# A change to a kernel

A Trainium2 kernel in raw Bass. Each change is traced through the code before it is run; then its result is given, and at the end why.

## The inputs

The reference program's inputs, by name, type and shape:

~~~text
x: float32 [8, 512, 2048]
ctx_4096: float32 [8, 512, 2048]
g_xattn: float32 [1]
g_ffn: float32 [1]
L0_ffn_W_base: float32 [2048, 2048]
L0_ffn_b_base: float32 [2048]
L0_ffn_W_gate: float32 [8, 2048]
L0_ffn_W_thr: float32 [2048]
L0_ffn_b_thr: float32 [1]
L0_ffn_A_w: float32 [8, 16, 2048]
L0_ffn_B_w: float32 [8, 2048, 16]
~~~

## The kernel

This version passes the check below. Parts that the changes do not touch are left out, as marked.

~~~python
import concourse.bass as bass
from concourse import mybir
from contextlib import ExitStack
import numpy as np
B, L, D = 8, 512, 2048
C = 512
HALF = L // 2
TT = L // 128
NCH = D // C
STEPS = B * NCH
CT = C // 128
TOPK = int(2 * np.log(L))
EPS = 1e-5
ROWS = B * L // 128
E, R = 8, 16
KD = D // 128
NG = E * R + E + 1
# ... lines 18 to 20 left out
ER, EI, EIZ, ERZM, ERZP, OR, OI = range(7)
FWD = 7 * 2 * 128
INV = 4 * HALF
TABLE = FWD + INV + 128
# ... lines 25 to 39 left out
def newton(dve, step, done, sqrt_done, sqrt_n, var, std, tmp, mean, scale, bias, factor):
    ALU = mybir.AluOpType
    dve.wait_ge(sqrt_done, sqrt_n)
    dve.reciprocal(scale[:, :], std[:, :]).then_inc(step, 1)
    dve.wait_ge(step, done + 1)
    dve.tensor_tensor(tmp[:, :], scale[:, :], scale[:, :], ALU.mult).then_inc(step, 1)
    dve.wait_ge(step, done + 2)
    dve.tensor_tensor(tmp[:, :], tmp[:, :], var[:, :], ALU.mult).then_inc(step, 1)
    dve.wait_ge(step, done + 3)
    dve.tensor_scalar(tmp[:, :], tmp[:, :], -0.5 * factor, 1.5 * factor, ALU.mult, ALU.add).then_inc(step, 1)
    dve.wait_ge(step, done + 4)
    dve.tensor_tensor(scale[:, :], scale[:, :], tmp[:, :], ALU.mult).then_inc(step, 1)
    dve.wait_ge(step, done + 5)
    dve.scalar_tensor_tensor(out=bias[:, :], in0=mean, scalar=-1.0, in1=scale[:, :],
                             op0=ALU.mult, op1=ALU.mult).then_inc(step, 1)
def flamingo_kernel(nc, x, ctx_v, g_xattn, g_ffn, w_base, b_base, w_gate, w_thr, b_thr, a_w, b_w,
                    tables, out):
    f32, f16 = mybir.dt.float32, mybir.dt.float16
    ALU, ACT, AX = mybir.AluOpType, mybir.ActivationFunctionType, mybir.AxisListType
    ds = bass.ds
    x2 = nc.dram_tensor("x2_scratch", (B, L, D), f32, kind="Internal").ap()
    x_t = x.rearrange("b (k p) c -> b p k c", p=128)
    v_t = ctx_v.rearrange("b (k p) c -> b p k c", p=128)
    x2_t = x2.rearrange("b (k p) c -> b p k c", p=128)
    x_rows = x.rearrange("b (k p) c -> (b k) p c", p=128)
    x2_rows = x2.rearrange("b (k p) c -> (b k) p c", p=128)
    out_rows = out.rearrange("b (k p) c -> (b k) p c", p=128)
    whole = ExitStack()
    with whole:
        def sem(name):
            return whole.enter_context(nc.semaphore(name))
# ... lines 71 to 123 stand in the diff
            table = sb("table", [128, FWD + INV])
            fwd = table[:, 0:FWD].rearrange("p (a j g) -> p a j g", a=7, j=2)
            inv = table[:, FWD:FWD + INV].rearrange("p (a q) -> p a q", a=4)
            xt = sb("xt", [128, 2, TT, C])
            qf = sb("qf", [128, TT, C])
            vt = sb("vt", [128, 2, TT, C])
# ... lines 130 to 134 left out
            prod_b = sb("prod_b", [128, 4, C])
            halves = sb("halves", [128, CT, C])
            corr = sb("corr", [128, CT, C])
            top = sb("top", [128, CT, 16])
            neg_max, w_sum, w_inv = sb("neg_max", [128, CT]), sb("w_sum", [128, CT]), sb("w_inv", [128, CT])
            w_time = sb("w_time", [128, TT, C])
# ... lines 141 to 155 stand in the diff
            corr_ready, top_ready, exp_made, w_made, w_scaled = (sem("corr_ready"), sem("top_ready"), sem("exp_made"),
                                                                 sem("w_made"), sem("w_scaled"))
            w_turned, w_copied, wspec_made, wspec_copied = (sem("w_turned"), sem("w_copied"), sem("wspec_made"),
                                                            sem("wspec_copied"))
            term_made, term_added, dc_added, out_made, out_used = (sem("term_made"), sem("term_added"), sem("dc_added"),
# ... lines 161 to 179 stand in the diff
            Q_TABLES = [ER, EIZ, ERZM, OR, OI]
            @block.sync
            def _(sp):
                def load_v(i, par):
                    if least(i) >= 2:
                        sp.wait_ge(v_made, 8 * (i - 1))
                    b, c = i // NCH, (i % NCH) * C
                    sp.nop(nofuse=True)
                    sp.dma_start(vt[:, par, :, :], v_t[b, :, :, ds(c, C)]).then_inc(v_loaded[par], 16)
                    sp.dma_start(v_last[:, par, :], ctx_v[b, L - 1:L, ds(c, C)].to_broadcast([128, C]))\
                      .then_inc(v_loaded[par], 16)
                def load_x(i, par):
                    if least(i) >= 2:
                        sp.wait_ge(q_folded, 4 * (i - 1))
# ... lines 194 to 228 stand in the diff
                    for n in range(8):
                        if n < 4:
                            if least(i) >= 1:
# ... lines 232 to 239 left out
                        for j in range(2):
                            rhs = vt[:, par, 2 + j, :] if n < 4 else kf[:, j + (2 if tab >= OR else 0), :]
                            mm = pe.matmul(back[n % 4][:, :], fwd[:, tab, j, :], rhs, start=(j == 0), stop=(j == 1))
                        mm.then_inc(v_made, 1)
                def q_spectra(i):
                    for n in range(5):
# ... lines 246 to 256 left out
                        for j in range(2):
                            mm = pe.matmul(front[n % 3][:, :], fwd[:, tab, j, :], qf[:, j + (2 if tab >= OR else 0), :],
                                           start=(j == 0), stop=(j == 1))
                        mm.then_inc(q_made, 1)
                def turn_w(c):
                    for j in range(TT):
# ... lines 263 to 266 left out
                        for ct in range(CT):
                            if j == 0:
                                pe.wait_ge(w_scaled, 4 * c + ct + 1)
                            mm = pe.transpose(back[j][:, ct * 128:(ct + 1) * 128], corr[:, ct, j * 128:(j + 1) * 128],
                                              ident[:, :])
                        mm.then_inc(w_turned, 1)
                def w_spectra(c):
                    for k in range(10):
# ... lines 275 to 283 left out
                        for j in range(2):
                            mm = pe.matmul(front[(5 + k) % 3][:, :], fwd[:, tab, j, :], w_time[:, 2 * y + j, :],
                                           start=(j == 0), stop=(j == 1))
                        mm.then_inc(wspec_made, 1)
                def correlate(i):
                    pe.wait_ge(prod_made, 2 * (i + 1))
                    for ct in range(CT):
# ... lines 291 to 294 left out
                        for o in range(2):
                            for k in range(2):
                                slot = o + 2 * k
                                mm = pe.matmul(back[ct][:, o * HALF:(o + 1) * HALF],
                                               prod_a[:, slot, ct * 128:(ct + 1) * 128], inv[:, slot, :],
                                               start=(k == 0), stop=(k == 1))
                        mm.then_inc(corr_made, 1)
                def out_tiles(c):
                    for j in range(TT):
# ... lines 304 to 309 left out
                        if j == 0:
                            pe.wait_ge(dc_added, 3 * c + 2)
                        if j == 2:
                            pe.wait_ge(dc_added, 3 * c + 3)
                        h, p = OUT_ORDER[j] // 2, OUT_ORDER[j] % 2
                        for slot in range(4):
                            mm = pe.matmul(back[j][:, :], inv[:, slot, p * 128:(p + 1) * 128], spec_o[:, h, slot, :],
                                           start=(slot == 0), stop=(slot == 3))
                        mm.then_inc(out_made, 1)
# ... lines 319 to 325 stand in the diff
                        turn_w(i - 1)
                        w_spectra(i - 1)
                    if most(i) < STEPS:
                        correlate(i)
                    if most(i) + 1 < STEPS:
                        v_spectra(i + 1, 1 - par)
                    if least(i) >= 1:
                        out_tiles(i - 1)
                steps(pe, step)
            @block.scalar
# ... lines 336 to 345 stand in the diff
                    for n in range(8):
                        act.wait_ge(v_made, 8 * i + n + 1)
                        to = (spec_v1 if n < 4 else spec_v)[:, par, n % 4, :]
                        act.activation(to, back[n % 4][:, :], ACT.Copy).then_inc(v_copied, 1)
                def copy_w(c):
                    if least(c) >= 1:
                        act.wait_ge(wspec_made, 10 * c)
                    for j in range(TT):
                        act.wait_ge(w_turned, 4 * c + j + 1)
                        act.activation(w_time[:, j, :], back[j][:, :], ACT.Copy).then_inc(w_copied, 1)
# ... lines 356 to 362 left out
                def copy_halves(i):
                    if least(i) >= 1:
                        act.wait_ge(w_made, 4 * i)
                    for ct in range(CT):
                        act.wait_ge(corr_made, 4 * i + ct + 1)
                        act.activation(halves[:, ct, :], back[ct][:, :], ACT.Copy).then_inc(halves_copied, 1)
                def weigh(i):
                    act.wait_ge(top_ready, 1 + 4 * i)
                    for ct in range(CT):
                        act.activation(halves[:, ct, :], corr[:, ct, :], ACT.Exp, bias=neg_max[:, ct:ct + 1])\
                           .then_inc(exp_made, 1)
                    act.wait_ge(top_ready, 4 * (i + 1))
# ... lines 375 to 386 stand in the diff
                        normalise(i + 1, 1 - par)
                        copy_v(i + 1, 1 - par)
                    if most(i) < STEPS:
                        weigh(i)
                steps(act, step)
            @block.vector
            def _(dve):
# ... lines 394 to 428 left out
                def top_k(i):
# ... lines 430 to 432 left out
                    for ct in range(CT):
                        e, o = halves[:, ct, 0:HALF], halves[:, ct, HALF:C]
                        dve.wait_ge(halves_copied, 4 * i + ct + 1)
                        dve.tensor_tensor(corr[:, ct, 0:HALF], e, o, ALU.add).then_inc(corr_ready, 1)
                        dve.tensor_tensor(corr[:, ct, HALF:C], e, o, ALU.subtract).then_inc(corr_ready, 1)
                    base = 20 * i
                    for ct in range(CT):
                        dve.wait_ge(corr_ready, base + 2 * ct + 2)
                        dve.nop(nofuse=True)
                        dve.max(top[:, ct, 0:8], corr[:, ct, :]).then_inc(corr_ready, 1)
                    dve.wait_ge(corr_ready, base + 12)
                    dve.tensor_scalar(neg_max[:, :], top[:, :, 0], -1.0, None, ALU.mult).then_inc(top_ready, 1)
# ... lines 445 to 447 left out
                    for ct in range(CT):
                        dve.wait_ge(corr_ready, base + 12 + ct + 1)
                        dve.nop(nofuse=True)
                        dve.max(top[:, ct, 8:16], prod_b[:, ct, :]).then_inc(corr_ready, 1)
                    for ct in range(CT):
                        dve.wait_ge(corr_ready, base + 16 + ct + 1)
                        dve.wait_ge(exp_made, 4 * i + ct + 1)
                        dve.scalar_tensor_tensor(out=corr[:, ct, :], in0=corr[:, ct, :], scalar=top[:, ct, TOPK - 1:TOPK],
                                                 in1=halves[:, ct, :], op0=ALU.is_ge, op1=ALU.mult,
# ... lines 457 to 484 stand in the diff
                def prepare_v(i, par):
                    pool.wait_ge(v_loaded[par], 32 * (i // 2 + 1))
                    if least(i) >= 1:
# ... lines 488 to 492 left out
                    for j in range(4):
                        pool.tensor_tensor(kf[:, j, :], vt[:, par, j % 2, :], vt[:, par, 2 + j % 2, :],
                                           ALU.add if j < 2 else ALU.subtract).then_inc(k_folded, 1)
                def fold_q(i, par):
                    if least(i) >= 1:
                        pool.wait_ge(q_made, 5 * i)
                    pool.wait_ge(x_normed, 4 * (i + 1))
                    for j in range(4):
                        pool.tensor_tensor(qf[:, j, :], xt[:, par, j % 2, :], xt[:, par, 2 + j % 2, :],
                                           ALU.add if j < 2 else ALU.subtract).then_inc(q_folded, 1)
                def sum_qk(i):
                    pool.wait_ge(q_used, 5 * (i + 1))
                    pool.tensor_tensor(prod_a[:, 0:2, :], prod_a[:, 0:2, :], prod_b[:, 0:2, :], ALU.add)\
# ... lines 506 to 518 stand in the diff
                        pool.wait_ge(term_made, 12 * c + made)
                        if own:
                            pool.wait_ge(term_added, 8 * c + own)
                        pool.tensor_tensor(to, to, term[:, t % 3], sign).then_inc(term_added, 1)
                        if t in (1, 7):
                            if t == 1:
# ... lines 525 to 542 stand in the diff
        with ExitStack() as s:
            def sb(name, shape, dt=f32):
                return s.enter_context(nc.sbuf_tensor(name, shape, dt))
            w_hi, w_lo = sb("w_hi", [128, KD, D], f16), sb("w_lo", [128, KD, D], f16)
            ag_hi, ag_lo = sb("ag_hi", [128, KD, NG], f16), sb("ag_lo", [128, KD, NG], f16)
# ... lines 548 to 554 stand in the diff
            var, std, tmp = sb("var2", [128, ROWS]), sb("std2", [128, ROWS]), sb("tmp2", [128, ROWS])
            thr_b, out_gate = sb("thr_b", [128, 1]), sb("out_gate", [128, 1])
            logit = sb("logit", [128, NG])
            lmax, esum, erec, wsum, wzero = (sb(n, [128, 1]) for n in ("lmax", "esum", "erec", "wsum", "wzero"))
            thr = sb("thr", [128, 1])
            gate = sb("gate", [128, E])
            hw = sb("hw", [128, E * R])
            hwt_hi, hwt_lo = sb("hwt_hi", [128, 128], f16), sb("hwt_lo", [128, 128], f16)
            row_loaded = [sem("wrow_loaded0"), sem("wrow_loaded1")]
            small_loaded, b_loaded = sem("small_loaded"), sem("b_loaded")
            wt_made, wt_hi, wt_lo = sem("wt_made"), sem("wt_hi"), sem("wt_lo")
            ln2_step, ln2_sqrt, bias_ready = sem("ln2_step"), sem("ln2_sqrt"), sem("bias_ready")
# ... lines 567 to 579 left out
            with nc.Block() as block:
                @block.sync
                def _(sp):
                    sp.dma_start(bias[:, :], b_base.rearrange("(a n) -> a n", a=1).to_broadcast([128, D])).then_inc(small_loaded, 16)
                    sp.dma_start(thr_b[:, :], b_thr.to_broadcast([128, 1])).then_inc(small_loaded, 16)
                    b_view = norm[:, :].rearrange("p (n e r) -> p n e r", e=E, r=R)
                    for e in range(E):
                        sp.dma_start(b_view[:, :, e, :], b_w[e].rearrange("(n p) r -> p n r", p=128)).then_inc(b_loaded, 16)
                    for n in range(JOBS):
                        if n >= 2:
                            sp.wait_ge(wt_made, 4 * (n - 1))
                        if n < NW:
                            sp.dma_start(row[:, n % 2, :], w_base[n * 128:(n + 1) * 128, :]).then_inc(row_loaded[n % 2], 16)
                        elif n == NW:
                            sp.dma_start(row[:, n % 2, :], a_w.rearrange("e r d -> (e r) d")).then_inc(row_loaded[n % 2], 16)
                        else:
                            sp.dma_start(row[0:E, n % 2, :], w_gate).then_inc(row_loaded[n % 2], 16)
                            sp.dma_start(row[E:E + 1, n % 2, :], w_thr.rearrange("(a n) -> a n", a=1)).then_inc(row_loaded[n % 2], 16)
                @block.tensor
                def _(pe):
                    for n in range(JOBS):
                        pe.wait_ge(row_loaded[n % 2], 16 * (n // 2 + 1) + (16 if n == JOBS - 1 else 0))
                        rows = 128 if n <= NW else E + 1
                        for q in range(4):
# ... lines 604 to 607 left out
                            for k in range(4):
                                d = (4 * q + k) * 128
                                mm = pe.transpose(view[:, k, :], row[0:rows, n % 2, d:d + 128], ident[0:rows, 0:rows])
                            mm.then_inc(wt_made, 1)
                    pe.wait_ge(b_loaded, 16 * E)
                    for q in range(4):
# ... lines 614 to 616 left out
                        for k in range(4):
                            mm = pe.transpose(bank[g % 8][:, k * 128:(k + 1) * 128], norm[:, (4 * q + k) * 128:(4 * q + k + 1) * 128],
# ... lines 619 to 621 left out
                def _(act):
                    for g in range(4 * JOBS + 4):
                        act.wait_ge(wt_made, g + 1)
                        if g < 4 * JOBS:
                            to, view = weight_target(g // 4, g % 4, 0), weight_bank(g // 4, g % 4)
                        else:
                            q = g - 4 * JOBS
                            to, view = b_hi[:, q * 512:(q + 1) * 512], bank[g % 8][:, :]
                        act.activation(to, view, ACT.Copy, scale=W_SCALE).then_inc(wt_hi, 1)
                    act.wait_ge(ln2_step, 1)
                    act.activation(std[:, :], var[:, :], ACT.Sqrt).then_inc(ln2_sqrt, 1)
                @block.vector
                def _(dve):
# ... lines 635 to 648 left out
                    dve.tensor_scalar(var[:, :], mv[:, :, 1], EPS, None, ALU.add).then_inc(ln2_step, 1)
                    newton(dve, ln2_step, 1, ln2_sqrt, 1, var, std, tmp, mv[:, :, 0], ln2_scale, ln2_bias, N_SCALE)
                    dve.wait_ge(small_loaded, 32)
                    dve.tensor_scalar(bias[:, :], bias[:, :], gates[:, 1:2], None, ALU.mult).then_inc(bias_ready, 1)
                    dve.tensor_scalar(out_gate[:, :], gates[:, 1:2], DESCALE, None, ALU.mult).then_inc(bias_ready, 1)
                    dve.tensor_scalar(thr_b[:, :], thr_b[:, :], -1.0, None, ALU.mult).then_inc(bias_ready, 1)
            x2_loaded = [sem("x2_loaded0"), sem("x2_loaded1")]
            out_stored = [sem("out_stored0"), sem("out_stored1")]
            normed, turned, nt_hi_made, nt_lo_made = sem("normed"), sem("turned"), sem("nt_hi_made"), sem("nt_lo_made")
# ... lines 658 to 663 stand in the diff
            FLOOP = (2, ROWS - 2)
            def fleast(i):
                return i if isinstance(i, int) else FLOOP[0]
            def fmost(i):
                return i if isinstance(i, int) else FLOOP[1] - 1
# ... lines 669 to 676 left out
            with nc.Block() as block:
                @block.sync
                def _(sp):
                    def load(i, par):
                        if fleast(i) >= 2:
                            sp.wait_ge(out_stored[par], 16 * (i // 2))
                        sp.nop(nofuse=True)
                        sp.dma_start(row[:, par, :], x2_rows[i]).then_inc(x2_loaded[par], 16)
                    def step(i, par):
                        if fmost(i) + 1 < ROWS:
                            load(i + 1, 1 - par)
                        sp.wait_ge(out_ready, 4 * (i + 1))
                        sp.nop(nofuse=True)
                        sp.dma_start(out_rows[i], row[:, par, :]).then_inc(out_stored[par], 16)
                    load(0, 0)
                    tiles(sp, step)
                    for par in range(2):
                        sp.wait_ge(out_stored[par], 16 * ROWS // 2)
                @block.tensor
                def _(pe):
                    def turn(i):
                        pe.wait_ge(normed, i + 1)
                        for q in range(4):
                            if q >= 2 or fleast(i) >= 1:
                                pe.wait_ge(nt_hi_made, 4 * i + q - 1)
                                pe.wait_ge(nt_lo_made, 4 * i + q - 1)
                            for k in range(4):
# ... lines 704 to 733 stand in the diff
                            cols = slice(o * 512, (o + 1) * 512)
                            pe.matmul(dense[o][:, :], hwt_hi[:, :], b_hi[:, cols], start=False, stop=False)
                            pe.matmul(dense[o][:, :], hwt_hi[:, :], b_lo[:, cols], start=False, stop=False)
# ... lines 737 to 746 stand in the diff
                @block.scalar
                def _(act):
                    def normalise(i, par):
                        act.wait_ge(x2_loaded[par], 16 * (i // 2 + 1))
                        if fleast(i) >= 1:
# ... lines 752 to 763 stand in the diff
                        if fleast(i) >= 1:
                            act.wait_ge(gate_step, GATE_OPS * i)
                        act.activation(logit[:, :], logit_bank[:, 0:NG], ACT.Copy, scale=DESCALE)\
# ... lines 767 to 773 left out
                    def hw_hi(i):
                        if fleast(i) >= 1:
                            act.wait_ge(dense_made, 4 * i)
                        act.wait_ge(hw_turned, i + 1)
                        act.activation(hwt_hi[:, :], hw_bank[:, 0:128], ACT.Copy).then_inc(hwt_hi_made, 1)
                    def step(i, par):
# ... lines 780 to 800 stand in the diff
                        def chain(op):
                            op.then_inc(gate_step, 1)
# ... lines 803 to 823 left out
                    def hw_lo(i):
                        if fleast(i) >= 1:
                            dve.wait_ge(dense_made, 4 * i)
                        dve.wait_ge(hwt_hi_made, i + 1)
                        dve.tensor_tensor(hwt_lo[:, :], hw_bank[:, 0:128], hwt_hi[:, :], ALU.subtract).then_inc(hwt_lo_made, 1)
                    def finish(i, par):
                        dve.wait_ge(bias_added, i + 1)
                        for o in range(4):
                            cols = slice(o * 512, (o + 1) * 512)
                            dve.wait_ge(dense_made, 4 * i + o + 1)
                            dve.scalar_tensor_tensor(out=row[:, par, cols], in0=dense[o][:, :], scalar=out_gate[:, :],
# ... lines 835 to 845 stand in the diff
                    def step(i, par):
                        pool.wait_ge(normed, i + 1)
                        pool.tensor_tensor(row[:, par, :], row[:, par, :], bias[:, :], ALU.add).then_inc(bias_added, 1)
                    pool.wait_ge(bias_ready, 3)
                    tiles(pool, step)
# ... lines 851 to 865 left out
~~~

## The check

Each version is built for the chip and then run in the instruction-level simulator with its race detector on. The run must end, and the outputs must be finite and agree with the reference within bounds. A version can fail by a data race, a semaphore race, a deadlock, NaN or inf, wrong values, a read of memory that it has not written, or a refusal by the build. The simulator fills memory that was never written with NaN and refuses most reads of bytes that still belong to an earlier tile.

## Change 1, to the kernel above

~~~diff
--- before.py
+++ after.py
@@ -71,53 +71,11 @@
         def keep(name, shape, dt=f32):
             return whole.enter_context(nc.sbuf_tensor(name, shape, dt))
         ident = keep("ident", [128, 128])
-        ln1_scale, ln1_bias = keep("ln1_scale", [128, ROWS]), keep("ln1_bias", [128, ROWS])
+        gates_raw = keep("gates_raw", [128, 2])
         x2_stats = keep("x2_stats", [128, ROWS, NCH, 6])
         gates = keep("gates", [128, 2])
         bank = [whole.enter_context(nc.psum_tensor(f"bank{n}", [128, 512], f32)) for n in range(8)]
         ident_loaded, gates_loaded, gates_ready = sem("ident_loaded"), sem("gates_loaded"), sem("gates_ready")
-        NB0 = 4
-        with ExitStack() as s:
-            xrow = s.enter_context(nc.sbuf_tensor("xrow", [128, NB0, D], f32))
-            stats = s.enter_context(nc.sbuf_tensor("stats", [128, ROWS, NCH, 6], f32))
-            mv = s.enter_context(nc.sbuf_tensor("mv", [128, ROWS, 2], f32))
-            var, std, tmp = (s.enter_context(nc.sbuf_tensor(n, [128, ROWS], f32)) for n in ("var", "std", "tmp"))
-            row_loaded = [sem(f"row_loaded{n}") for n in range(NB0)]
-            row_used, ln1_step, ln1_sqrt = sem("row_used"), sem("ln1_step"), sem("ln1_sqrt")
-            block = s.enter_context(nc.Block())
-            @block.sync
-            def _(sp):
-                sp.dma_start(ident[:, :], tables[:, FWD + INV:TABLE]).then_inc(ident_loaded, 16)
-                sp.dma_start(gates[:, 0:1], g_xattn.to_broadcast([128, 1])).then_inc(gates_loaded, 16)
-                sp.dma_start(gates[:, 1:2], g_ffn.to_broadcast([128, 1])).then_inc(gates_loaded, 16)
-                for n in range(NB0):
-                    sp.dma_start(xrow[:, n, :], x_rows[n]).then_inc(row_loaded[n], 16)
-                with sp.Fori(1, ROWS // NB0) as m:
-                    for n in range(NB0):
-                        sp.wait_ge(row_used, (m - 1) * NB0 + n + 1)
-                        sp.nop(nofuse=True)
-                        sp.dma_start(xrow[:, n, :], x_rows[m * NB0 + n]).then_inc(row_loaded[n], 16)
-            @block.scalar
-            def _(act):
-                act.wait_ge(gates_loaded, 32)
-                act.activation(gates[:, :], gates[:, :], ACT.Tanh).then_inc(gates_ready, 1)
-                act.wait_ge(ln1_step, 1)
-                act.activation(std[:, :], var[:, :], ACT.Sqrt).then_inc(ln1_sqrt, 1)
-            @block.vector
-            def _(dve):
-                with dve.Fori(0, ROWS // NB0) as m:
-                    for n in range(NB0):
-                        dve.wait_ge(row_loaded[n], 16 * (m + 1))
-                        for q in range(NCH):
-                            op = dve.bn_stats(stats[:, m * NB0 + n, q, :], xrow[:, n, q * C:(q + 1) * C])
-                        op.then_inc(row_used, 1)
-                dve.wait_ge(row_used, ROWS)
-                for r in range(ROWS):
-                    op = dve.bn_aggr(mv[:, r, :], stats[:, r, :, :].rearrange("p a b -> p (a b)"))
-                op.then_inc(row_used, 1)
-                dve.wait_ge(row_used, ROWS + 1)
-                dve.tensor_scalar(var[:, :], mv[:, :, 1], EPS, None, ALU.add).then_inc(ln1_step, 1)
-                newton(dve, ln1_step, 1, ln1_sqrt, 1, var, std, tmp, mv[:, :, 0], ln1_scale, ln1_bias, 1.0)
         with ExitStack() as s:
             def sb(name, shape, dt=f32):
                 return s.enter_context(nc.sbuf_tensor(name, shape, dt))
@@ -141,15 +99,21 @@
             spec_w = sb("spec_w", [128, 2, 5, C])
             spec_o = sb("spec_o", [128, 2, 4, C])
             term = sb("term", [128, 3, 2, C])
-            xres = sb("xres", [128, 2, TT, C])
-            v_dc = sb("v_dc", [1, 2, C])
+            xres = sb("xres", [128, TT, C])
+            xstat = sb("xstat", [128, TT, C])
+            x_stats = sb("x_stats", [128, TT, NCH, 6])
+            mv, var, std, tmp = sb("mv", [128, TT, 2]), sb("var", [128, TT]), sb("std", [128, TT]), sb("tmp", [128, TT])
+            ln1_scale, ln1_bias = sb("ln1_scale", [128, TT]), sb("ln1_bias", [128, TT])
+            v_dc = sb("v_dc", [1, C])
             dc_factor = sb("dc_factor", [1, 128])
             front, back = bank[0:3], bank[3:7]
             table_loaded, dc_factor_set = sem("table_loaded"), sem("dc_factor_set")
             x_loaded = [sem("x_loaded0"), sem("x_loaded1")]
             v_loaded = [sem("v_loaded0"), sem("v_loaded1")]
-            res_loaded = [sem("res_loaded0"), sem("res_loaded1")]
-            x2_stored = [sem("x2_stored0"), sem("x2_stored1")]
+            res_loaded, dc_loaded, x2_stored = sem("res_loaded"), sem("dc_loaded"), sem("x2_stored")
+            xstat_loaded, xstat_used = sem("xstat_loaded"), sem("xstat_used")
+            ln1_var, ln1_sqrt, ln1_ready = sem("ln1_var"), sem("ln1_sqrt"), sem("ln1_ready")
+            mv_made, ln1_step = sem("mv_made"), sem("ln1_step")
             x_normed, q_folded, v_shifted, k_folded = sem("x_normed"), sem("q_folded"), sem("v_shifted"), sem("k_folded")
             q_made, q_used, v_made, v_copied = sem("q_made"), sem("q_used"), sem("v_made"), sem("v_copied")
             prod_made, corr_made, halves_copied = sem("prod_made"), sem("corr_made"), sem("halves_copied")
@@ -161,19 +125,19 @@
                                                                    sem("out_made"), sem("out_used"))
             x2_reduced = sem("x2_reduced")
             block = s.enter_context(nc.Block())
-            LOOP = (2, STEPS - 2)
+            LOOP, TURN = (2, STEPS - 2), NCH
             def least(i):
                 return i if isinstance(i, int) else LOOP[0]
             def most(i):
                 return i if isinstance(i, int) else LOOP[1] - 1
-            def steps(eng, step, after=None):
+            def steps(eng, step):
                 for i in range(LOOP[0]):
-                    step(i, i % 2)
-                with eng.Fori(0, (LOOP[1] - LOOP[0]) // 2) as m:
-                    for u in range(2):
-                        step(2 * m + (LOOP[0] + u), u)
+                    step(i, i % 2, i % NCH)
+                with eng.Fori(0, (LOOP[1] - LOOP[0]) // TURN) as m:
+                    for u in range(LOOP[0], LOOP[0] + TURN):
+                        step(TURN * m + u, u % 2, u % NCH)
                 for i in range(LOOP[1], STEPS + 1):
-                    step(i, i % 2)
+                    step(i, i % 2, i % NCH)
             OUT_ORDER = [2, 3, 0, 1]
             W_TABLES = [ER, ERZP, OR, EIZ, OI]
             V_TABLES = [ER, OR, EI, OI]
@@ -194,35 +158,48 @@
                     b, c = i // NCH, (i % NCH) * C
                     sp.nop(nofuse=True)
                     sp.dma_start(xt[:, par, :, :], x_t[b, :, :, ds(c, C)]).then_inc(x_loaded[par], 16)
-                def load_res(i, par):
-                    if least(i) >= 2:
-                        sp.wait_ge(x2_stored[par], 16 * (i // 2))
-                        sp.nop(nofuse=True)
-                        sp.wait_ge(dc_added, 3 * (i - 1))
+                def load_res(i):
+                    if least(i) >= 1:
+                        sp.wait_ge(x2_stored, 16 * i)
                     b, c = i // NCH, (i % NCH) * C
                     sp.nop(nofuse=True)
-                    sp.dma_start(xres[:, par, :, :], x_t[b, :, :, ds(c, C)]).then_inc(res_loaded[par], 16)
-                    sp.dma_start(v_dc[:, par, :], ctx_v[b, L - 1:L, ds(c, C)]).then_inc(res_loaded[par], 16)
-                def store(i, par):
+                    sp.dma_start(xres[:, :, :], x_t[b, :, :, ds(c, C)]).then_inc(res_loaded, 16)
+                    sp.dma_start(v_dc[:, :], ctx_v[b, L - 1:L, ds(c, C)]).then_inc(dc_loaded, 16)
+                def store(i):
                     sp.wait_ge(x2_reduced, 4 * (i + 1))
                     b, c = i // NCH, (i % NCH) * C
                     sp.nop(nofuse=True)
-                    sp.dma_start(x2_t[b, :, :, ds(c, C)], xres[:, par, :, :]).then_inc(x2_stored[par], 16)
+                    sp.dma_start(x2_t[b, :, :, ds(c, C)], xres[:, :, :]).then_inc(x2_stored, 16)
                 sp.dma_start(table[:, :], tables[:, 0:FWD + INV]).then_inc(table_loaded, 16)
-                for i in range(2):
-                    load_v(i, i)
-                    load_x(i, i)
-                def step(i, par):
-                    if most(i) < STEPS:
-                        load_res(i, par)
+                def load_stats(n):
+                    if least(n) >= 1:
+                        sp.wait_ge(xstat_used, n)
+                    sp.nop(nofuse=True)
+                    b, c = n // NCH, (n % NCH) * C
+                    sp.dma_start(xstat[:, :, :], x_t[b, :, :, ds(c, C)]).then_inc(xstat_loaded, 16)
+                load_stats(0)
+                load_v(0, 0)
+                load_x(0, 0)
+                for n in range(1, NCH):
+                    load_stats(n)
+                sp.dma_start(ident[:, :], tables[:, FWD + INV:TABLE]).then_inc(ident_loaded, 16)
+                sp.dma_start(gates_raw[:, 0:1], g_xattn.to_broadcast([128, 1])).then_inc(gates_loaded, 16)
+                sp.dma_start(gates_raw[:, 1:2], g_ffn.to_broadcast([128, 1])).then_inc(gates_loaded, 16)
+                load_v(1, 1)
+                load_x(1, 1)
+                load_stats(NCH)
+                def step(i, par, phase):
+                    if least(i) >= 1:
+                        load_res(i - 1)
                     if most(i) + 2 < STEPS:
                         load_v(i + 2, par)
                         load_x(i + 2, par)
-                    if least(i) >= 1:
-                        store(i - 1, 1 - par)
+                    if most(i) + NCH + 1 < STEPS:
+                        load_stats(i + NCH + 1)
+                    if least(i) >= 1:
+                        store(i - 1)
                 steps(sp, step)
-                for par in range(2):
-                    sp.wait_ge(x2_stored[par], 16 * STEPS // 2)
+                sp.wait_ge(x2_stored, 16 * STEPS)
             @block.tensor
             def _(pe):
                 def v_spectra(i, par):
@@ -319,7 +296,7 @@
                 pe.wait_ge(table_loaded, 16)
                 pe.wait_ge(ident_loaded, 16)
                 v_spectra(0, 0)
-                def step(i, par):
+                def step(i, par, phase):
                     if most(i) < STEPS:
                         q_spectra(i)
                     if least(i) >= 1:
@@ -336,10 +313,10 @@
             def _(act):
                 def normalise(i, par):
                     act.wait_ge(x_loaded[par], 16 * (i // 2 + 1))
+                    act.wait_ge(ln1_ready, i // NCH + 1)
                     for t in range(TT):
-                        row = (i // NCH) * TT + t
-                        act.activation(xt[:, par, t, :], xt[:, par, t, :], ACT.Identity, bias=ln1_bias[:, ds(row, 1)],
-                                       scale=ln1_scale[:, ds(row, 1)]).then_inc(x_normed, 1)
+                        act.activation(xt[:, par, t, :], xt[:, par, t, :], ACT.Identity, bias=ln1_bias[:, t:t + 1],
+                                       scale=ln1_scale[:, t:t + 1]).then_inc(x_normed, 1)
                 def copy_v(i, par):
                     if least(i) >= 2:
                         act.wait_ge(term_made, 12 * (i - 1))
@@ -375,12 +352,20 @@
                     for ct in range(CT):
                         act.activation(corr[:, ct, :], corr[:, ct, :], ACT.Copy, scale=w_inv[:, ct:ct + 1])\
                            .then_inc(w_scaled, 1)
+                def deviation(b):
+                    act.wait_ge(ln1_var, b + 1)
+                    act.activation(std[:, :], var[:, :], ACT.Sqrt).then_inc(ln1_sqrt, 1)
+                act.wait_ge(gates_loaded, 32)
+                act.activation(gates[:, :], gates_raw[:, :], ACT.Tanh).then_inc(gates_ready, 1)
+                deviation(0)
                 normalise(0, 0)
                 copy_v(0, 0)
-                def step(i, par):
+                def step(i, par, phase):
                     if least(i) >= 1:
                         copy_w(i - 1)
                         copy_wspec(i - 1)
+                    if phase == NCH - 2 and most(i) + NCH < STEPS:
+                        deviation(i // NCH + 1)
                     if most(i) < STEPS:
                         copy_halves(i)
                     if most(i) + 1 < STEPS:
@@ -457,28 +442,57 @@
                                                  accum_out=w_sum[:, ct:ct + 1]).then_inc(w_made, 1)
                     dve.wait_ge(w_made, 4 * (i + 1))
                     dve.reciprocal(w_inv[:, :], w_sum[:, :]).then_inc(top_ready, 3)
-                def residual(c, par):
-                    dve.wait_ge(res_loaded[par], 32 * (c // 2 + 1))
+                def residual(c):
+                    dve.wait_ge(res_loaded, 16 * (c + 1))
                     row, chunk = (c // NCH) * TT, c % NCH
                     for j in range(TT):
                         t = OUT_ORDER[j]
                         dve.wait_ge(out_made, 4 * c + j + 1)
-                        dve.scalar_tensor_tensor(out=xres[:, par, t, :], in0=back[j][:, :], scalar=gates[:, 0:1],
-                                                 in1=xres[:, par, t, :], op0=ALU.mult, op1=ALU.add).then_inc(out_used, 1)
+                        dve.scalar_tensor_tensor(out=xres[:, t, :], in0=back[j][:, :], scalar=gates[:, 0:1],
+                                                 in1=xres[:, t, :], op0=ALU.mult, op1=ALU.add).then_inc(out_used, 1)
                     for j in range(TT):
                         t = OUT_ORDER[j]
                         dve.wait_ge(out_used, 4 * c + j + 1)
-                        dve.bn_stats(x2_stats[:, row + t, chunk, :], xres[:, par, t, :]).then_inc(x2_reduced, 1)
-                def step(i, par):
+                        dve.bn_stats(x2_stats[:, row + t, chunk, :], xres[:, t, :]).then_inc(x2_reduced, 1)
+                def take_stats(n, chunk):
+                    dve.wait_ge(xstat_loaded, 16 * (n + 1))
+                    for t in range(TT):
+                        op = dve.bn_stats(x_stats[:, t, chunk, :], xstat[:, t, :])
+                    op.then_inc(xstat_used, 1)
+                def variance(b):
+                    dve.wait_ge(xstat_used, NCH * (b + 1))
+                    for t in range(TT):
+                        op = dve.bn_aggr(mv[:, t, :], x_stats[:, t, :, :].rearrange("p a b -> p (a b)"))
+                    op.then_inc(mv_made, 1)
+                    dve.wait_ge(mv_made, b + 1)
+                    dve.tensor_scalar(var[:, :], mv[:, :, 1], EPS, None, ALU.add).then_inc(ln1_var, 1)
+                def scales(b):
+                    newton(dve, ln1_step, 6 * b, ln1_sqrt, b + 1, var, std, tmp, mv[:, :, 0], ln1_scale, ln1_bias, 1.0)
+                    dve.wait_ge(ln1_step, 6 * (b + 1))
+                    dve.tensor_copy(tmp[:, :], ln1_bias[:, :]).then_inc(ln1_ready, 1)
+                def step(i, par, phase):
                     if most(i) < STEPS:
                         q_times_k(i, par)
+                    more = most(i) + NCH + 1 < STEPS
+                    if more:
+                        take_stats(i + NCH + 1, (phase + 1) % NCH)
+                    if more and phase == NCH - 2:
+                        variance(i // NCH + 1)
                     if least(i) >= 1:
                         v_times_w(i - 1, 1 - par)
                     if most(i) < STEPS:
                         top_k(i)
                     if least(i) >= 1:
-                        residual(i - 1, 1 - par)
+                        residual(i - 1)
+                    if more and phase == NCH - 2:
+                        dve.wait_ge(x_normed, 4 * (i + 2))
+                        scales(i // NCH + 1)
+                for n in range(NCH):
+                    take_stats(n, n)
+                variance(0)
+                scales(0)
                 dve.wait_ge(gates_ready, 1)
+                take_stats(NCH, 0)
                 steps(dve, step)
             @block.gpsimd
             def _(pool):
@@ -506,13 +520,13 @@
                         .then_inc(prod_made, 1)
                     pool.tensor_tensor(prod_a[:, 2:4, :], prod_a[:, 2:4, :], prod_b[:, 2:4, :], ALU.subtract)\
                         .then_inc(prod_made, 1)
-                def sum_vw(c, par):
+                def sum_vw(c):
                     o1r, o1i, o0r, o0i = spec_o[:, 1, 0:2, :], spec_o[:, 1, 2:4, :], spec_o[:, 0, 0:2, :], spec_o[:, 0, 2:4, :]
                     todo = [(o1r, ALU.add, 2, 0), (o1i, ALU.subtract, 4, 0), (o0r, ALU.add, 6, 0),
                             (o0i, ALU.subtract, 8, 0), (o0r, ALU.add, 9, 3), (o0i, ALU.add, 10, 4),
                             (o0r, ALU.add, 11, 5), (o0i, ALU.subtract, 12, 6)]
-                    pool.wait_ge(res_loaded[par], 32 * (c // 2 + 1))
-                    dc_row = v_dc[:, par, :].rearrange("p (a c) -> p a c", c=128)
+                    pool.wait_ge(dc_loaded, 16 * (c + 1))
+                    dc_row = v_dc[:, :].rearrange("p (a c) -> p a c", c=128)
                     pool.tensor_tensor(dc_row, dc_row, dc_factor[:, :].rearrange("p (a c) -> p a c", a=1).to_broadcast([1, CT, 128]),
                                        ALU.mult).then_inc(dc_added, 1)
                     for t, (to, sign, made, own) in enumerate(todo):
@@ -525,18 +539,18 @@
                                 pool.wait_ge(dc_added, 3 * c + 1)
                             pool.wait_ge(term_added, 8 * c + t + 1)
                             dc = spec_o[0:1, 1 if t == 1 else 0, 0, :]
-                            pool.tensor_tensor(dc, dc, v_dc[:, par, :], ALU.add).then_inc(dc_added, 1)
+                            pool.tensor_tensor(dc, dc, v_dc[:, :], ALU.add).then_inc(dc_added, 1)
                 pool.memset(dc_factor[:, :], float(L)).then_inc(dc_factor_set, 1)
                 pool.wait_ge(dc_factor_set, 1)
                 prepare_v(0, 0)
                 fold_q(0, 0)
-                def step(i, par):
+                def step(i, par, phase):
                     if most(i) < STEPS:
                         sum_qk(i)
                     if most(i) + 1 < STEPS:
                         prepare_v(i + 1, 1 - par)
                     if least(i) >= 1:
-                        sum_vw(i - 1, 1 - par)
+                        sum_vw(i - 1)
                     if most(i) + 1 < STEPS:
                         fold_q(i + 1, 1 - par)
                 steps(pool, step)
@@ -548,7 +562,7 @@
             b_hi, b_lo = sb("b_hi", [128, D], f16), sb("b_lo", [128, D], f16)
             row = sb("row", [128, 2, D])
             norm = sb("norm", [128, D])
-            nt_hi, nt_lo = sb("nt_hi", [128, 2, KD, 128], f16), sb("nt_lo", [128, 2, KD, 128], f16)
+            nt_hi, nt_lo = sb("nt_hi", [128, KD, 128], f16), sb("nt_lo", [128, KD, 128], f16)
             bias = sb("bias", [128, D])
             ln2_scale, ln2_bias = sb("ln2_scale", [128, ROWS]), sb("ln2_bias", [128, ROWS])
             mv = sb("mv2", [128, ROWS, 2])
@@ -658,6 +672,7 @@
             logits_made, logits_copied, exps_made, gate_step = (sem("logits_made"), sem("logits_copied"),
                                                                 sem("exps_made"), sem("gate_step"))
             hw_turned, hwt_hi_made, hwt_lo_made = sem("hw_turned"), sem("hwt_hi_made"), sem("hwt_lo_made")
+            base_made = sem("base_made")
             bias_added, dense_made, out_ready = sem("bias_added"), sem("dense_made"), sem("out_ready")
             dense, turn_bank, logit_bank, hw_bank = bank[0:4], bank[4:6], bank[6], bank[7]
             GATE_OPS = 11
@@ -704,30 +719,32 @@
                                 d = (4 * q + k) * 128
                                 mm = pe.transpose(turn_bank[q % 2][:, k * 128:(k + 1) * 128], norm[:, d:d + 128], ident[:, :])
                             mm.then_inc(turned, 1)
-                    def logits(i, par):
+                    def logits(i):
                         if fleast(i) >= 1:
                             pe.wait_ge(logits_copied, i)
                         pe.wait_ge(nt_hi_made, 4 * (i + 1))
                         pe.wait_ge(nt_lo_made, 4 * (i + 1))
                         acc = logit_bank[:, 0:NG]
                         for k in range(KD):
-                            pe.matmul(acc, nt_hi[:, par, k, :], ag_hi[:, k, :], start=(k == 0), stop=False)
-                            pe.matmul(acc, nt_hi[:, par, k, :], ag_lo[:, k, :], start=False, stop=False)
-                            mm = pe.matmul(acc, nt_lo[:, par, k, :], ag_hi[:, k, :], start=False, stop=(k == KD - 1))
+                            pe.matmul(acc, nt_hi[:, k, :], ag_hi[:, k, :], start=(k == 0), stop=False)
+                            pe.matmul(acc, nt_hi[:, k, :], ag_lo[:, k, :], start=False, stop=False)
+                            mm = pe.matmul(acc, nt_lo[:, k, :], ag_hi[:, k, :], start=False, stop=(k == KD - 1))
                         mm.then_inc(logits_made, 1)
-                    def base(i, par):
+                    def base(i):
                         for k in range(KD):
                             for n, (a, w) in enumerate(((nt_hi, w_hi), (nt_hi, w_lo), (nt_lo, w_hi))):
                                 for o in range(4):
                                     if k == 0 and n == 0 and fleast(i) >= 1:
                                         pe.wait_ge(out_ready, 4 * (i - 1) + o + 1)
-                                    pe.matmul(dense[o][:, :], a[:, par, k, :], w[:, k, o * 512:(o + 1) * 512],
-                                              start=(k == 0 and n == 0), stop=False)
-                    def experts(i):
+                                    mm = pe.matmul(dense[o][:, :], a[:, k, :], w[:, k, o * 512:(o + 1) * 512],
+                                                   start=(k == 0 and n == 0), stop=False)
+                        mm.then_inc(base_made, 1)
+                    def turn_hw(i):
                         pe.wait_ge(gate_step, GATE_OPS * (i + 1))
                         if fleast(i) >= 1:
                             pe.wait_ge(hwt_lo_made, i)
                         pe.transpose(hw_bank[:, 0:128], hw[:, :], ident[:, :]).then_inc(hw_turned, 1)
+                    def experts(i):
                         pe.wait_ge(hwt_hi_made, i + 1)
                         pe.wait_ge(hwt_lo_made, i + 1)
                         for o in range(4):
@@ -737,10 +754,11 @@
                             pe.matmul(dense[o][:, :], hwt_lo[:, :], b_hi[:, cols], start=False, stop=True)\
                               .then_inc(dense_made, 1)
                     def step(i, par):
-                        logits(i, par)
+                        logits(i)
+                        base(i)
+                        turn_hw(i)
                         if fmost(i) + 1 < ROWS:
                             turn(i + 1)
-                        base(i, par)
                         experts(i)
                     turn(0)
                     tiles(pe, step)
@@ -752,12 +770,12 @@
                             act.wait_ge(turned, 4 * i)
                         act.activation(norm[:, :], row[:, par, :], ACT.Identity, bias=ln2_bias[:, ds(i, 1)],
                                        scale=ln2_scale[:, ds(i, 1)]).then_inc(normed, 1)
-                    def turned_hi(i, par):
-                        if fleast(i) >= 2:
-                            act.wait_ge(dense_made, 4 * (i - 1))
+                    def turned_hi(i):
+                        if fleast(i) >= 1:
+                            act.wait_ge(base_made, i)
                         for q in range(4):
                             act.wait_ge(turned, 4 * i + q + 1)
-                            act.activation(nt_hi[:, par, 4 * q:4 * q + 4, :].rearrange("p k t -> p (k t)"),
+                            act.activation(nt_hi[:, 4 * q:4 * q + 4, :].rearrange("p k t -> p (k t)"),
                                            turn_bank[q % 2][:, :], ACT.Copy).then_inc(nt_hi_made, 1)
                     def gating(i):
                         act.wait_ge(logits_made, i + 1)
@@ -780,21 +798,22 @@
                         gating(i)
                         if fmost(i) + 1 < ROWS:
                             normalise(i + 1, 1 - par)
-                            turned_hi(i + 1, 1 - par)
                         hw_hi(i)
+                        if fmost(i) + 1 < ROWS:
+                            turned_hi(i + 1)
                     normalise(0, 0)
-                    turned_hi(0, 0)
+                    turned_hi(0)
                     tiles(act, step)
                 @block.vector
                 def _(dve):
-                    def turned_lo(i, par):
-                        if fleast(i) >= 2:
-                            dve.wait_ge(dense_made, 4 * (i - 1))
+                    def turned_lo(i):
+                        if fleast(i) >= 1:
+                            dve.wait_ge(base_made, i)
                         for q in range(4):
                             dve.wait_ge(nt_hi_made, 4 * i + q + 1)
-                            dve.tensor_tensor(nt_lo[:, par, 4 * q:4 * q + 4, :].rearrange("p k t -> p (k t)"),
+                            dve.tensor_tensor(nt_lo[:, 4 * q:4 * q + 4, :].rearrange("p k t -> p (k t)"),
                                               turn_bank[q % 2][:, :],
-                                              nt_hi[:, par, 4 * q:4 * q + 4, :].rearrange("p k t -> p (k t)"),
+                                              nt_hi[:, 4 * q:4 * q + 4, :].rearrange("p k t -> p (k t)"),
                                               ALU.subtract).then_inc(nt_lo_made, 1)
                     def gating(i):
                         done = [0]
@@ -835,11 +854,11 @@
                                                      in1=row[:, par, cols], op0=ALU.mult, op1=ALU.add).then_inc(out_ready, 1)
                     def step(i, par):
                         gating(i)
+                        hw_lo(i)
                         if fmost(i) + 1 < ROWS:
-                            turned_lo(i + 1, 1 - par)
-                        hw_lo(i)
+                            turned_lo(i + 1)
                         finish(i, par)
-                    turned_lo(0, 0)
+                    turned_lo(0)
                     tiles(dve, step)
                 @block.gpsimd
                 def _(pool):
~~~

### Trace

1. Hunks in order.
- Whole first block removed; `gates_raw` is added; `ident`, `gates` and LN1 statistics lose their old writers.
- `xres`, `v_dc` become single; `xstat` holds one chunk; `x_stats`, `mv`, `var`, `std`, `tmp`, `ln1_scale`, `ln1_bias` become per-batch tiles; semaphores `xstat_loaded`, `xstat_used`, `ln1_var`, `ln1_sqrt`, `ln1_ready`, `mv_made`, `ln1_step`, `dc_loaded` are new.
- `steps` unrolls by `TURN = NCH` and passes a `phase`.
- SP: `load_res`, `store`, `load_stats`, reordered prologue.
- ACT: `normalise` waits on `ln1_ready`; `deviation` added.
- DVE: `residual` single-buffered; `take_stats`, `variance`, `scales` added.
- Pool: `sum_vw` waits on `dc_loaded`.
- Second phase: `nt_hi`, `nt_lo` single, guarded by `base_made`; `turn_hw` split from `experts`; ACT and DVE orders swapped.

2. Constants. `NCH = D // C` is 4, `STEPS = B * NCH` is 32, `LOOP` is (2, 30), `TURN` is 4. The loop has 28 // 4 = 7 trips, with `u` in 2..5, so i = 4m + u covers 2..29. Parity `u % 2` and phase `u % 4` agree with i since 4m is a multiple of both. Steps 0, 1 and 30, 31, 32 are plain Python ints.

3. Removed block. `ident` is now loaded by SP with `ident_loaded`, awaited by PE in `pe.wait_ge(ident_loaded, 16)`. `gates_raw` gets two DMAs, and ACT waits for 32 before the Tanh into `gates`; DVE waits `gates_ready` 1. Every moved name has a writer before its first read.

4. Prologue, first batch. SP issues `load_stats(0)`, then 1, 2, 3, each waiting `xstat_used` n. DVE runs `take_stats(0..3)`, each waiting `xstat_loaded` 16(n+1), one DMA in flight at a time. The increment sits on the last of four `bn_stats`, and the Vector queue is strict FIFO. `variance(0)` waits `xstat_used` 4, then `mv_made` 1, and raises `ln1_var` to 1. ACT `deviation(0)` raises `ln1_sqrt` to 1, and `newton` goes on with `done = 0`. Its last increment is step 6, awaited before `tensor_copy`, which raises `ln1_ready` to 1. ACT `normalise(0, 0)` waits for 0 // 4 + 1 = 1: met.

5. Does SP stall in the prologue? `load_v(1, 1)` and `load_x(1, 1)` have no wait for int 1. `load_stats(4)` waits `xstat_used` 4, already coming. `take_stats(4, 0)` overwrites chunk 0 of `x_stats` only after `variance(0)` waited for `mv_made`. No cycle here.

6. Single `xres` and `v_dc`. `load_res(i)` waits `x2_stored` 16·i. `store(i-1)` waited for `x2_reduced`, that needs `out_made`, and `out_tiles` waits `dc_added` up to 3c + 3. So the last Pool read of `v_dc` precedes the next load through that chain. In step i, SP issues `load_res(i - 1)` before `store(i - 1)`, so step 1 loads chunk 0 and step 2 waits 16. The ordering holds.

7. Steps 0 and 1 for the statistics. SP: `if most(i) + NCH + 1 < STEPS`. With int i, `most(0)` is 0, 5 < 32, so `load_stats(5)`; `most(1)` gives 6 < 32, so `load_stats(6)`. DVE: `more` is true, giving `take_stats(5, 1)` and `take_stats(6, 2)`. Phases are 0 and 1, so neither `variance` nor `scales` is issued yet. `normalise(1)` and `normalise(2)` need `ln1_ready` 1: met.

8. The loop body. Are those same conditions still true for a register-valued i? `most` says `return i if isinstance(i, int) else LOOP[1] - 1`, so for every loop i it returns 29. For the old look-ahead, `most(i) + 2 < STEPS` is 31 < 32, true, which fits a loop ending at `STEPS - 2`. For the new one, `most(i) + NCH + 1` is 34, and 34 < 32 is false. The condition is Python, decided once while the body is traced, so the whole loop contains no `load_stats`.

9. On DVE `more = most(i) + NCH + 1 < STEPS` is likewise false in all four unrolled bodies, so `take_stats`, `variance` and `scales` are absent from the loop. On ACT `phase == NCH - 2 and most(i) + NCH < STEPS` tests 33 < 32: false, so `deviation` is absent too. The three engines agree with each other, and no one of them waits for a missing partner by this route.

10. Does the tail make up for it? i = 30 gives 35, 31 gives 36, 32 gives 37: all false. Phase 2 appears at i = 2, 6, ..., 26 inside the loop and at 30 in the tail; all are excluded. Hence `variance` and `scales` are each called only with b = 0, and the only increment `ln1_ready` ever receives is the one in step 4. Its final value is 1.

11. Who waits for more? In the loop ACT does `if most(i) + 1 < STEPS`, 30 < 32, true, so `normalise(i + 1, 1 - par)` is present. It holds `act.wait_ge(ln1_ready, i // NCH + 1)`. Trip m = 0: u = 2, i = 2, normalise(3) needs 3 // 4 + 1 = 1, met. u = 3, i = 3, normalise(4) needs 4 // 4 + 1 = 2. The value stays 1, so ACT stops for good.

12. What follows from that stop. `x_normed` stays at 16. Pool `fold_q(4, ...)` waits `x_normed` 20 and stops. PE's `q_spectra(4)` lacks folded input. ACT's own `weigh(3)` comes after `normalise(4)` in the step, so `exp_made` stays short of 13 and DVE's `top_k(3)` waits in `dve.wait_ge(exp_made, 4 * i + ct + 1)`. No remaining engine can raise `ln1_ready`.

13. Could another fault come earlier? Up to step 3 the single buffers are ordered as in steps 4 to 6. `xstat` replaces the 8 KiB saved in `xres` (4·512·4 bytes) and the small tiles add little, while `nt_hi` and `nt_lo` halve. `bn_stats` and `bn_aggr` take the same operand widths as before. `ln1_scale[:, t:t + 1]` is a per-partition scalar, as ScalarE allows. Nothing refuses the build on these lines.

14. Second phase, briefly. `turned_hi(i)` waits `base_made` i, and `base` increments on its last matmul; `logits` precedes `base` on PE, whose matmuls complete in program order. PE `turn(i + 1)` needs `nt_hi_made` and `nt_lo_made` while ACT and DVE first do `hw_hi` and `hw_lo`, which need only `turn_hw`, issued earlier. No cycle is seen, but the kernel does not get here.

15. Weighing. The certain fault on every schedule is step 11: a wait for `ln1_ready` of 2 that nothing can meet, because the look-ahead of five steps is switched off by `most` returning 29 throughout the loop. The forecast is a hang in the first loop trip, unless an earlier race in an unprinted line is reported.

Verdict before the run: it deadlocks (chance of passing: 3 in 100).

### Result

The version deadlocked.

~~~text
DeadlockException: Deadlock detected!
simulate(): machine quiescent with 14 timeline(s) still parked — deadlock:
  The program has branches, so an instruction said to be still to come may never run.
  Core 0: ACT is stuck at I-2161 (Activation, kernel.py:318): ln1_ready (Sem116) is 1 and must be >= 2. Everything found on this core that adds to it has run; DVE I-2681 (TensorCopy, kernel.py:472) is the last in program order.
  Core 0: PL is stuck at I-4352 (TensorTensor, kernel.p
~~~

## Trying a fix

Steps 8 to 11 hold: `ln1_ready` is 1 and the ACT `Activation` needs 2. `LOOP` ends too late for the five-step look-ahead. Ending it at 26 lets `most` return 25, enabling all three guards; integer steps handle the tail. `FLOOP` looks only one row ahead.

~~~diff
--- before.py
+++ after.py
@@ -126,5 +126,5 @@
             x2_reduced = sem("x2_reduced")
             block = s.enter_context(nc.Block())
-            LOOP, TURN = (2, STEPS - 2), NCH
+            LOOP, TURN = (2, STEPS - NCH - 2), NCH
             def least(i):
                 return i if isinstance(i, int) else LOOP[0]
~~~

Six trips cover steps 2 to 25 without changing parity or phase. The guards become 30 < 32 and 29 < 32, and integer step 26 loads chunk 31 and makes the last scales. Each `scales` waits for its batch's last normalisation, which ACT issues before `weigh`, so no cycle appears. The risk is a hidden fault in left-out waits or the second phase, neither reached far before; the printed orderings outweigh it. Chance of passing: 87 in 100.

The patched version passed the check.

The run confirms the bound in the simulator; the patched version was not run on a chip. The patch cures the fault, giving up one of seven loop trips: four more steps are unrolled in the tail. "Each `scales` waits for its batch's last normalisation" is false: `scales(0)` has no such wait, and each later call follows a wait for the previous batch's last normalisation.

## Why change 1 failed

A register-valued step has one bound for all trips, and Python decides a guard once, while it traces the body. A false guard therefore removes its work from every trip. The rule is the code's own.

`LOOP` also ended at `STEPS - 2` in the passing kernel. Its deepest printed look-ahead was two steps, and its scales were made before the loop.

A chip would hang too (not run): the code has no other increment, and the Trainium skill's page on debugging hangs lists unsatisfiable semaphore waits as a cause.

The trace in hindsight. The forecast before the first run and its cause were right; steps 8 to 11 decided it and hold.

Step 14 is false in "which need only `turn_hw`": for later rows `hw_hi` and `hw_lo` also wait for `dense_made` at `4 * i`, and `hw_lo` waits for `hwt_hi_made`. Step 1 is false in calling `ln1_sqrt` and `ln1_step` new: the removed block made semaphores of the same names. Neither slip touches the forecast.

The first result settles that the build accepts the version and that no earlier fault stopped it. Step 14's doubt about a second-phase cycle is settled for the simulator by the patched version, which passed.

To carry over. When a change deepens a look-ahead inside a partly unrolled loop whose guards use one bound for all trips, evaluate each guard with that bound and check that the loop's end leaves the deeper look-ahead to the plain tail steps.
